# A change to a kernel

A Trainium2 kernel in raw Bass. Each change is traced through the code before it is run; then its result is given, and at the end why.

## The inputs

From the reference program:

~~~python
kernel_name = 'mk_perceiver_d2_seqx_r2_5f44da'
~~~

The reference program's inputs, by name, type and shape:

~~~text
x: float32 [1, 256, 512]
ctx_1024: float32 [1, 25088, 512]
L0_xattn_W: float32 [512, 1024]
L0_xattn_b: float32 [512]
L0_attn_Wqkv: float32 [1536, 512]
L0_attn_bqkv: float32 [1536]
L0_attn_Wo: float32 [512, 512]
L0_attn_bo: float32 [512]
L0_ffn_gate_w: float32 [16, 512]
L0_ffn_gate_bias: float32 [16]
L0_ffn_w1: float32 [16, 384, 512]
L0_ffn_w2: float32 [16, 512, 384]
L0_ffn_w3: float32 [16, 384, 512]
L0_ffn_ws1: float32 [384, 512]
L0_ffn_ws2: float32 [512, 384]
L0_ffn_ws3: float32 [384, 512]
L1_xattn_Wq: float32 [512, 512]
L1_xattn_bq: float32 [512]
L1_xattn_Wk: float32 [512, 512]
L1_xattn_bk: float32 [512]
L1_xattn_Wv: float32 [512, 512]
L1_xattn_bv: float32 [512]
L1_xattn_Wo: float32 [512, 512]
L1_xattn_bo: float32 [512]
L1_attn_w_qkv: float32 [512, 1536]
L1_attn_b_qkv: float32 [1536]
L1_attn_w_o: float32 [512, 512]
L1_attn_b_o: float32 [512]
L1_ffn_gate_w: float32 [512, 8]
L1_ffn_gate_b: float32 [8]
L1_ffn_w1: float32 [8, 512, 2048]
L1_ffn_b1: float32 [8, 2048]
L1_ffn_w2: float32 [8, 2048, 512]
L1_ffn_b2: float32 [8, 512]
L1_ffn_ln_g: float32 [512]
L1_ffn_ln_b: float32 [512]
~~~

## The kernel

This version passes the check below. Parts that the changes do not touch are left out, as marked.

~~~python
from contextlib import ExitStack
import numpy as np
import concourse.bass as bass
from concourse import mybir
P = 128
F32 = mybir.dt.float32
F32R = mybir.dt.float32r
ALU = mybir.AluOpType
ACT = mybir.ActivationFunctionType
AX = mybir.AxisListType
D = 512
NC = 4
# ... lines 13 to 21 left out
SCALE = float(1.0 / np.sqrt(np.float32(32.0)))
NEG = -1.0e30
C_L0Q, C_L0K, C_L1XQ, C_L1XK, C_L1AQ, C_L1AK = 0, 4, 8, 12, 16, 20
# ... lines 25 to 34 stand in the diff
AHEAD = 2
V_FIRST = 9
# ... lines 37 to 40 left out
PASSES = ((0, 0), (0, 1), (1, 0))
# ... lines 42 to 47 left out
wkv_hi wv_dve wv_pool wk_pool sums early_hi early_lo early_mm early_out p1_mm x_bias mean_rhs mean_mm x_mean
bq_scaled qk_mm qk_out av_mm av_out x_abias sc_mm sc_max sc_exp sc_rcp scaled turn_mm turn_dve turn_act amix_mm amix_out ao_mm x_attn
f0_xs f0_xs_act f0_hi f0_lo f0_plo f0_up f0_silu f0_mul f0_hhi f0_hlo f0_dn f0_acc gate_mm gate_sig gate_comb
ctx_hi ctx_lo kp_mm k_hi k_lo kr_out kr_hi kr_lo q_mm q_out q_split vp_mm v_out s_mm s_max s_exp s_rcp vs mix_mm ot xo_mm x_xo x_xbias
f1_xs f1_xs_act f1_hi f1_lo f1_plo f1_up f1_gelu f1_hhi f1_hlo f1_dn f1_acc g1_mm g1_sub g1_exp g1_comb g1_turn g1_pt b2_mm b2_out f1_half x_lnb y_out
""".split()
# ... lines 54 to 64 stand in the diff
    def __init__(self, sem):
        self.sem, self.n = sem, 0
    def up(self, by=1):
        self.n += by
        return by
class Waits:
    def __init__(self, e, sems):
        self.e, self.sems, self.passed = e, sems, {}
    def wait_ge(self, name, value):
        name, before = COUNTED_ON.get(name, (name, 0))
        value += before
        if self.passed.get(name, 0) < value:
            self.passed[name] = value
            self.e.wait_ge(self.sems[name], value)
# ... lines 79 to 118 left out
def lo0(x, m):
    return ("f0_plo", m + 1) if x == 0 and m < 2 else ("f0_lo", 3 * x + m - 1)
# ... lines 121 to 135 stand in the diff
        def sb(name, shape, dt=F32, over=None):
            return (over or ctx).enter_context(nc.sbuf_tensor(name, shape, dt))
        X = sb("X", [P, 2, D])
        XT = sb("XT", [P, NC, 256])
        BI = sb("BI", [P, 4, D])
        BC = sb("BC", [P, 24])
        ident = sb("ident", [P, P])
# ... lines 143 to 150 left out
        small = sb("small", [P, 1024])
        PB = ctx.enter_context(nc.psum_tensor("PB", [P, 8, 512], F32))
        vscr = nc.dram_tensor("v_scr", (2 * NST, P, D), F32, kind="Internal").ap()
        def bank(b, o=0, n=512):
            return PB[:, b, o:o + n]
# ... lines 156 to 194 left out
        RW = sb("RW", [P, 3, 4096], over=ctx)
        WSA = sb("WSA", [P, 2, 2, 2048], F32R)
        AL = sb("AL", [P, 12288], over=life)
        life.close()
        WSB = sb("WSB", [P, 2, 2, 2048], F32R)
# ... lines 200 to 203 left out
        MS = sb("MS", [P, 1024])
# ... lines 205 to 207 left out
        XG = sb("XG", [P, 2, 2, NC, 256], F32R)
        PM = sb("PM", [P, 2, 2, 256], F32R)
# ... lines 210 to 221 stand in the diff
        VR = RAW[:, :, :].rearrange("p r f -> p (r f)").rearrange("p (r n) -> p r n", r=6)
        VKEPT = WF[:, 1].rearrange("p m f -> p (m f)").rearrange("p (r n) -> p r n", r=len(KEPT))
        def v_place(r):
            return VKEPT[:, r - KEPT.start] if r in KEPT else VR[:, ring_place(r) % 6]
        sums = small[:, 0:4 * NG]
        csum = small[:, 400:404]
        w0 = W0[:, :].rearrange("p (m c n) -> p m c n", m=2, c=NC)
        SBC = AR[:, 10240:10752].rearrange("p (c i) -> p c i", c=NC)
        class Attention:
            def __init__(self, u, W, A, PT, cq, ck, rv, ro, d_w, mask, blocks, roll):
                NB = len(blocks)
                self.u, self.cq, self.ck, self.rv, self.ro, self.d_w = u, cq, ck, rv, ro, d_w
# ... lines 234 to 269 left out
        WS1 = (WSA, WSB)
        lng, lnb = LN[:, 0], LN[:, 1]
        b2 = MS[0:8, 0:512]
        b1 = MS[:, 512:640]
# ... lines 274 to 276 left out
        comb1 = small[:, 80:96].rearrange("p (i n) -> p i n", i=2)
        lg1, rk1, t81 = (small[:, o:o + 16] for o in (112, 128, 144))
        US = XT[:, :, :].rearrange("p (r b) i -> p r (b i)", r=2)
        HFX = HF1[:, :, :].rearrange("p (r b) i -> p r (b i)", r=2)
        HSX = HS1[:, :, :, :].rearrange("p (r b) h i -> p r (b h i)", r=2).rearrange("p r (h f) -> p r h f", h=2)
# ... lines 282 to 286 left out
        def sync_program(e):
# ... lines 288 to 392 left out
            def load_piece(n):
                if n >= 3:
                    w.wait_ge(*lo1(n - 3, 0))
                e.dma_start(RW[:, n % 3, 0:2048], a["l1f"][n][:, 0:2048]).then_inc(S[f"d_p{n % 3}"], 16)
                if n >= 3:
# ... lines 398 to 423 stand in the diff
            e.dma_start(WL, a["l1a"]).then_inc(S["d_wl"], 16)
            load_piece(0)
            w.wait_ge("av_mm", 4)
            load_piece(1)
            e.dma_start(LN[:, :, :], a["lngb"].unsqueeze(0).to_broadcast([P, 2, D])).then_inc(S["d_ln"], 16)
            e.dma_start(b2, a["b2"]).then_inc(S["d_b2"], 16)
            e.dma_start(MS[:, 512:680], a["l1g"]).then_inc(S["d_b1"], 16)
# ... lines 431 to 451 stand in the diff
            w.wait_ge("d_out", 32)
        def tensor_program(e):
            w = Waits(e, S)
            def idle_products(n, b):
                for _ in range(n):
                    e.matmul(bank(b, 0, 128), ident[:, :], ident[:, :], start=True, stop=True)
            def turn_x(u, b=0, idle=(0, 0), ib=5):
                w.wait_ge("const", 1)
                for i in range(2):
                    idle_products(idle[i], ib)
                    w.wait_ge("ln_xn", 2 * u + i + 1)
                    for c in range(NC):
                        m = e.transpose(bank(b + c // 2, 256 * (c % 2) + 128 * i, 128),
                                        xns[u][:, i, 128 * c:128 * c + 128], ident[:, :])
# ... lines 466 to 471 left out
            def early_v(r, parts):
# ... lines 473 to 476 left out
                for z in parts:
                    xh, wh = PASSES[z]
# ... lines 479 to 658 left out
            def project_k(u, kb=4, steps=range(3 * NC)):
                q, ch = u // 4, u % 4
                w.wait_ge("ctx_lo", 2 * q + 2)
                for n in steps:
                    z, c = n // NC, n % NC
                    wh, xh = PASSES[z]
# ... lines 665 to 668 left out
            def project_v(n, part, cs=range(NC)):
# ... lines 670 to 679 left out
                xh, wh = PASSES[part]
# ... lines 681 to 780 left out
            def up1(n):
# ... lines 782 to 787 left out
                for z, (wh, xh) in enumerate(UP_PASSES):
                    if wh:
                        w.wait_ge(*lo1(pc, 0))
                    if xh:
                        w.wait_ge("f1_xs", 3)
                    w1 = WS1[pc % 2][:, 0, wh, :].rearrange("p (c n) -> p c n", c=NC)
                    for c in range(NC):
                        m = e.matmul(bank(n % 4, 0, 256), w1[:, c, 128 * f:128 * f + 128], XS1[:, xh, c, :],
                                     start=(z == 0 and c == 0), stop=(z == 2 and c == 3))
                m.then_inc(S["f1_up"], 1)
            def down1(n, i):
# ... lines 799 to 801 left out
                w.wait_ge(*lo1(pc, 1))
                for z, (hh, wh) in enumerate(PASSES):
                    w2 = WS1[pc % 2][:, 1, wh, :].rearrange("p (f n) -> p f n", f=4)
                    m = e.matmul(bank(4 + 2 * (x % 2) + i), HS1[:, n % 4, hh, 128 * i:128 * i + 128], w2[:, f, :],
                                 start=(fc == 0 and z == 0), stop=(fc == 15 and z == 2))
# ... lines 807 to 817 stand in the diff
                e.matmul(bank(7, 16, 8), ones, rk1[:, 0:8], start=True, stop=False)
                e.matmul(bank(7, 16, 8), ones, rk1[:, 8:16], start=False, stop=True).then_inc(S["r_mm"], 1)
            def gather(p, h, cc, b):
# ... lines 821 to 846 stand in the diff
                    m = e.matmul(bank(b, 256, 1), PM[:, p % 2, i, z].bitcast(F32), CWT[:, i, s:s + 1],
# ... lines 848 to 891 stand in the diff
            def scatter(s):
                w.wait_ge("pt_out", s + 1)
                if s == 0:
                    w.wait_ge("f1_acc", 2)
                for i in range(2):
                    for h in range(2):
                        w.wait_ge(("y_hi", "y_lo")[h], s + 1)
                        t = e.matmul(bank(4 + i), PTS[:, s % 2, 128 * i:128 * i + 128], YS[:, h, :],
                                     start=(s == 0 and h == 0), stop=(s == SLOTS - 1 and h == 1))
                    if i:
                        t.then_inc(S["y_sc"], 1)
                    elif s == SLOTS - 1:
                        t.then_inc(S["f1_half"], 1)
            for n in range(16):
# ... lines 906 to 913 left out
                    m.then_inc(S["g1_mm"], 1)
# ... lines 915 to 922 stand in the diff
                if n == 4:
                    w.wait_ge("g1_comb", 1)
# ... lines 925 to 932 stand in the diff
            for m in range(NQ + 3):
                if m < NQ:
# ... lines 935 to 949 stand in the diff
                elif m - 2 < NQ:
                    down(m - 2)
        def scalar_program(e):
            w = Waits(e, S)
            def move_xt(u):
                w.wait_ge("turned", 2 * u + 2)
                e.activation(XT[:, 2:4, :], bank(1).rearrange("p (c i) -> p c i", c=2), ACT.Copy).then_inc(S["xt_act"], 1)
            w.wait_ge("d_wkv", 16)
            for c in range(NC):
                z = slice(512 * c, 512 * c + 512)
                e.activation(WKV[:, 2, c, :], wraw[:, z], ACT.Copy).then_inc(S["wkv_hi"], 1)
# ... lines 961 to 1063 left out
            def k_hi(u):
                w.wait_ge("kp_mm", u + 1)
                e.activation(KHL[:, u // 2, 0, u % 2, :], bank(KBANK[u]), ACT.Identity,
                             bias=BC[:, C_L1XK + u:C_L1XK + u + 1]).then_inc(S["k_hi"], 1)
            def exps(k, half):
# ... lines 1069 to 1072 left out
                for s in (2 * half, 2 * half + 1):
                    m = e.activation(EE[:, b, s, :], bank(2 * (k % 2) + half, 256 * (s % 2), 256), ACT.Exp,
                                     bias=nm[:, b, s:s + 1], accum_out=su[:, b, s:s + 1])
# ... lines 1076 to 1086 left out
            def split1(n, h):
                src = RW[:, n % 3, 2048 * h:2048 * h + 2048]
                w.wait_ge(f"d_w{n % 3}" if h else f"d_p{n % 3}", 16 * (n // 3 + 1))
                if n >= 2:
                    w.wait_ge("f1_dn" if h else "f1_up", 4 * (n - 2) + 4)
                for p in range(2):
                    z = slice(1024 * p, 1024 * p + 1024)
                    e.activation(WS1[n % 2][:, h, 0, z], src[:, z], ACT.Copy).then_inc(S["f1_hi"], 1)
            def gelu(n):
                w.wait_ge("f1_up", n + 1)
                if n >= 4:
                    w.wait_ge("f1_hlo", n - 3)
                e.activation(HF1[:, n % 4, :], bank(n % 4, 0, 256), ACT.Gelu,
                             bias=b1[:, n:n + 1]).then_inc(S["f1_gelu"], 1)
# ... lines 1101 to 1104 left out
            e.activation(d[:, :, 0:256 - o], s[:, :, o:256], ACT.Copy).then_inc(S["xt_act"], 1)
            e.activation(d[:, :, 256 - o:256], s[:, :, 0:o], ACT.Copy).then_inc(S["xt_act"], 1)
# ... lines 1107 to 1143 stand in the diff
                    w.wait_ge("g1_sub", 1)
                    e.activation(t81, t81, ACT.Exp).then_inc(S["g1_exp"], 1)
                if n // 4 + 1 < NPC and n % 4 in (1, 2):
                    split1(n // 4 + 1, n % 4 - 1)
# ... lines 1148 to 1161 stand in the diff
            def moments(src, i):
                e.bn_stats(st[:, i, :], src[:, i, :]).then_inc(seq.sem, seq.up())
# ... lines 1164 to 1166 left out
                e.tensor_scalar(rstd[:, i:i + 1], mv[:, i, 1:2], 1e-5, None, ALU.add).then_inc(S["ln_var"], 1)
            def normalised(u, i):
                w.wait_ge("ln_rstd", 2 * u + i + 1)
                e.tensor_scalar(xns[u][:, i, :], X[:, i, :], mv[:, i, 0:1], rstd[:, i:i + 1],
                                ALU.subtract, ALU.mult).then_inc(S["ln_xn"], 1)
# ... lines 1172 to 1180 left out
            def early_out(r):
# ... lines 1182 to 1185 left out
                e.tensor_tensor(v_place(r), bank(5 + r % 3), BI[:, BSLOT[R_XV], :], ALU.add).then_inc(S["early_out"], 1)
            for n in range(NPAIR):
                w.wait_ge(f"d_c{n % 4}", 16 * (n // 4 + 1))
                e.tensor_reduce(
                    sums[:, 8 * n:8 * n + 8], AR[:, 2048 * (n % 4):2048 * (n % 4) + 2048].rearrange("p (g f) -> p g f", f=GT),
                    axis=AX.X, op=ALU.add).then_inc(S["sums"], 1)
# ... lines 1192 to 1224 left out
            def attention(A):
# ... lines 1226 to 1238 left out
                def maxima(c):
# ... lines 1240 to 1244 left out
                    for i in range(2):
                        z0, nz = A.rng[i][0], len(A.rng[i])
                        e.tensor_reduce(nm_a[:, c, :, i], A.SM[:, c, :, 128 * z0:128 * (z0 + nz)],
                                        axis=AX.X, op=ALU.max, negate=True).then_inc(S["sc_max"], 1)
# ... lines 1249 to 1329 left out
                e.tensor_tensor(HF[:, 1, k, :], HF[:, 0, k, :], bank(k, 256, 256), ALU.mult).then_inc(S["f0_mul"], 1)
# ... lines 1331 to 1333 left out
                e.tensor_copy(HS[:, x % 2, k, 0, :], HF[:, 1, k, :]).then_inc(S["f0_hhi"], 1)
# ... lines 1335 to 1447 left out
            def maxima(k, half):
                w.wait_ge("s_mm", 2 * k + half + 1)
                e.tensor_reduce(
                    nm[:, k % RING, 2 * half:2 * half + 2], bank(2 * (k % 2) + half).rearrange("p (s i) -> p s i", s=2),
                    axis=AX.X, op=ALU.max, negate=True).then_inc(S["s_max"], 1)
# ... lines 1453 to 1536 left out
            def logits_less_max():
                w.wait_ge("g1_mm", 1)
                w.wait_ge("d_b1", 16)
                e.tensor_tensor(l3, b3, gbb.unsqueeze(1).to_broadcast([P, 2, 8]), ALU.add).then_inc(seq.sem, seq.up())
                e.wait_ge(seq.sem, seq.n)
                e.tensor_scalar(lg1, lg1, 1.0 / 0.9, None, ALU.mult).then_inc(seq.sem, seq.up())
                e.wait_ge(seq.sem, seq.n)
                e.tensor_reduce(mxv, l3, axis=AX.X, op=ALU.max).then_inc(seq.sem, seq.up())
                e.wait_ge(seq.sem, seq.n)
                e.tensor_tensor(t3, l3, mxv.unsqueeze(2).to_broadcast([P, 2, 8]), ALU.subtract).then_inc(S["g1_sub"], 1)
            def kept_and_combined():
# ... lines 1548 to 1551 left out
                e.tensor_tensor(t81, t81, rk1, ALU.mult).then_inc(seq.sem, seq.up())
                e.wait_ge(seq.sem, seq.n)
                e.tensor_reduce(sv, t3, axis=AX.X, op=ALU.add).then_inc(seq.sem, seq.up())
                e.wait_ge(seq.sem, seq.n)
# ... lines 1556 to 1597 stand in the diff
                    for i in range(2):
# ... lines 1599 to 1637 stand in the diff
                e.tensor_scalar(YS[:, 0, :], bank(6 + s % 2), WC[:, s:s + 1], None, ALU.mult).then_inc(S["y_hi"], 1)
                w.wait_ge("y_hi", s + 1)
                e.scalar_tensor_tensor(out=YS[:, 1, :], in0=bank(6 + s % 2), scalar=WC[:, s:s + 1], in1=YS[:, 0, :].bitcast(F32),
                                       op0=ALU.mult, op1=ALU.subtract).then_inc(S["y_lo"], 1)
            for n in range(16):
# ... lines 1643 to 1645 left out
                if n == 2:
# ... lines 1647 to 1671 stand in the diff
                    rest_up(0)
            for m in range(NQ + 3):
# ... lines 1674 to 1698 stand in the diff
                else:
                    w.wait_ge("f1_half", 1)
                w.wait_ge("f1_acc", 2)
                e.tensor_tensor(ACC[:, i, :], ACC[:, i, :], bank(4 + i), ALU.add).then_inc(S["f1_acc"], 1)
            def y(i):
                w.wait_ge("ln_rstd", 13 + i)
                e.scalar_tensor_tensor(out=ACC[:, i, :], in0=ACC[:, i, :], scalar=mv[:, i, 0:1], in1=lng,
                                       op0=ALU.subtract, op1=ALU.mult).then_inc(seq.sem, seq.up())
                e.wait_ge(seq.sem, seq.n)
                w.wait_ge("x_lnb", i + 1)
                e.scalar_tensor_tensor(out=X[:, i, :], in0=ACC[:, i, :], scalar=rstd[:, i:i + 1], in1=X[:, i, :],
                                       op0=ALU.mult, op1=ALU.add).then_inc(S["y_out"], 1)
# ... lines 1711 to 1716 left out
        def gpsimd_program(e):
# ... lines 1718 to 1755 left out
                    e.tensor_tensor(d[1], src, d[0].bitcast(F32), ALU.subtract).then_inc(S["early_lo"], 1)
# ... lines 1757 to 1863 left out
            for n in range(16):
                w.wait_ge("f1_hhi", n + 1)
                e.tensor_tensor(HS1[:, n % 4, 1, :], HF1[:, n % 4, :], HS1[:, n % 4, 0, :].bitcast(F32),
                                ALU.subtract).then_inc(S["f1_hlo"], 1)
                if n in (5, 6):
# ... lines 1869 to 1881 stand in the diff
        @block.sync
        def _(e):
# ... lines 1884 to 1896 left out
def layout(inp):
# ... lines 1898 to 1911 left out
    w1 = np.concatenate([f["L0_ffn_w1"], f["L0_ffn_ws1"][None]])
    w2 = np.concatenate([f["L0_ffn_w2"], f["L0_ffn_ws2"][None]])
    w3 = np.concatenate([f["L0_ffn_w3"], f["L0_ffn_ws3"][None]])
    l0f = np.stack([flat(rows(w1[e].T), rows(w3[e].T), rows(w2[e].T)) for e in range(17)])
    l1f = []
# ... lines 1917 to 1950 left out
~~~

## The check

Each version is built for the chip and then run in the instruction-level simulator with its race detector on. The run must end, and the outputs must be finite and agree with the reference within bounds. A version can fail by a data race, a semaphore race, a deadlock, NaN or inf, wrong values, a read of memory that it has not written, or a refusal by the build. The simulator fills memory that was never written with NaN and refuses most reads of bytes that still belong to an earlier tile. The race detector takes semaphore waits and drains, with what follows from them, as order. Queue order serves between TensorE's matmuls and transposes, except in the row-tile case below; on another engine it does not order a compute instruction's write after an earlier compute instruction's read, whatever the distance. It also counts as data races, when nothing orders them, two engines on one PSUM bank and 32-partition quadrant, reads included; two matmuls from different row tiles of one tiling mode into one bank and quadrant; and two Pool instructions in which different Q7 cores both read or both write the same 16 partitions, the cores being counted from each operand's start partition. A wait on an engine's compute instruction covers its earlier compute instructions. Most reads of SBUF or PSUM bytes last written under another tensor's name are refused, padding included.

## Change 1, to the kernel above

~~~diff
--- before.py
+++ after.py
@@ -25,10 +25,24 @@
 R_L0X, R_L0V, R_L0O, R_XV, R_XO, R_AV, R_AO = range(7)
 BSLOT = [0, 1, 2, 3, 0, 1, 2]
 NPC = 4
+EXPERTS = 7
+SLOTS_OF = ((0, 1), (2,), (3, 4), (5,), (6, 7), (8,), (9,))
 SLOTS = 10
-OWN = 7
-NQ = 4 * SLOTS
+SEQ = [(s, x, q) for x in range(EXPERTS) for q in range(4) for s in SLOTS_OF[x]]
+NQ = len(SEQ)
+PIECES = 4 * EXPERTS
 PAIRS = SLOTS // 2
+PIECE_LAST = [max(m for m in range(NQ) if SEQ[m][1:] == (n // 4, n % 4)) for n in range(PIECES)]
+SLOT_FIRST = [min(m for m in range(NQ) if SEQ[m][0] == s) for s in range(SLOTS)]
+SLOT_LAST = [max(m for m in range(NQ) if SEQ[m][0] == s) for s in range(SLOTS)]
+GATHER = {SLOT_FIRST[2 * p] - 5 + z: (p, z // 2, z % 2) for p in range(1, PAIRS) for z in range(4)}
+PLACE = {SLOT_FIRST[2 * p] - 6: p for p in range(1, PAIRS)}
+TURN_PLACE = {SLOT_LAST[s] - 1: s for s in range(SLOTS)}
+RESULT = {SLOT_LAST[s] + 3: s for s in range(SLOTS)}
+CAST_UP = {PIECE_LAST[n - 2]: n for n in range(2, PIECES)}
+CAST_UP[-1] = 1
+CAST_DOWN = {PIECE_LAST[n - 2] + 3: n for n in range(2, PIECES)}
+CAST_DOWN.update({1: 0, 2: 1})
 LATE_V = {753: [(128, 0)], 755: [(128, 1)], 757: [(128, 2)], 761: [(129, 0)], 763: [(129, 1)], 765: [(129, 2)], 767: [(130, 0)], 768: [(130, 1)], 769: [(130, 2)], 771: [(131, 0)], 773: [(131, 1)], 775: [(131, 2)]}
 TURN_BANK = (4, 5, 0, 1)
 TURN_ACT = (0, 1, 9, 11, 13, 15)
@@ -54,11 +68,11 @@
 COUNTED_ON = {
     "d_w0": ("d_c1", 192), "d_w1": ("d_c2", 192), "d_w2": ("d_c3", 192), "d_b1o": ("d_g0", 16),
     "r_const": ("wv_pool", 1), "r_mm": ("p1_mm", 2), "r_tab": ("mean_rhs", 1), "r_place": ("wv_dve", 3),
-    "xt_hi": ("wkv_hi", 8), "xt_lo": ("f0_plo", 2), "ga_mm": ("gate_mm", 1), "ga_out": ("f0_acc", 34),
+    "r_cum": ("f0_acc", 34), "xt_hi": ("wkv_hi", 8), "xt_lo": ("f0_plo", 2), "ga_mm": ("gate_mm", 1), "ga_out": ("gate_sig", 1),
     "pt_mm": ("mean_mm", 1), "pt_out": ("x_mean", 2), "s1_hi": ("f0_hi", 51), "s1_lo": ("f0_lo", 49),
-    "s2_hi": ("f0_silu", 51), "s2_lo": ("f0_mul", 51), "s2_plo": ("f0_hlo", 51), "u_mm": ("f0_up", 51),
-    "u_out": ("f0_xs", 3), "t_mm": ("early_mm", 64), "h_gelu": ("f0_xs_act", 1), "h_hi": ("f0_hhi", 51),
-    "h_lo": ("early_lo", 32), "h_dn": ("f0_dn", 34), "y_hi": ("gate_comb", 1), "y_lo": ("early_out", 64),
+    "s2_hi": ("f0_silu", 51), "s2_lo": ("f0_mul", 51), "u_mm": ("f0_up", 51),
+    "u_out": ("early_hi", 32), "t_mm": ("early_mm", 64), "h_gelu": ("f0_xs_act", 1), "h_hi": ("f0_hhi", 51),
+    "h_lo": ("f0_xs", 3), "h_dn": ("f0_dn", 34), "y_hi": ("gate_comb", 1), "y_lo": ("early_out", 64),
     "y_sc": ("q_mm", 4),
 }
 class Tally:
@@ -121,15 +135,13 @@
 def lo1(n, h):
     return ("f1_plo", 2 * h + 2) if n == 0 else ("f1_lo", 4 * (n - 1) + 2 * h + 2)
 def before_up(m):
-    return ("f1_gelu", 13 + m) if m < 2 else ("u_out", m - 1)
+    return ("u_out", m) if m else ("f1_gelu", 13)
 def before_turn(m):
-    return ("f1_gelu", 15 + m) if m < 2 else ("h_gelu", m - 1)
+    return ("h_gelu", m) if m else ("f1_gelu", 14)
 def before_gelu(m):
     return ("f1_hlo", 14 + 2 * m) if m < 2 else ("h_lo", m - 1)
 def down_done(m):
     return ("f1_dn", 16 + 2 * m + 2) if m < 0 else ("h_dn", m + 1)
-def gathered(s):
-    return 4 + 2 * min(s, 2 * PAIRS - 2)
 def build(nc, a):
     ctx = ExitStack()
     with ctx:
@@ -210,12 +222,13 @@
         PTS = sb("PTS", [P, 2, 256], F32R)
         YS = sb("YS", [P, 2, D], F32R)
         KON = sb("KON", [P, 256])
+        CUM = sb("CUM", [P, 24])
         IO1 = sb("IO1", [P, P])
         RQ = sb("RQ", [P, 2, SLOTS])
         CWT = sb("CWT", [P, 2, SLOTS])
         WC = sb("WC", [P, SLOTS])
-        B1O = sb("B1O", [P, SLOTS - OWN, 16])
-        EI = sb("EI", [P, SLOTS - OWN], mybir.dt.int32)
+        B1O = sb("B1O", [P, EXPERTS, 16])
+        EI = sb("EI", [P, EXPERTS], mybir.dt.int32)
         S = {name: ctx.enter_context(nc.semaphore(name)) for name in SEMAPHORES}
         S.update((name, S[held]) for name, (held, _) in COUNTED_ON.items())
         wraw = WF[:, 0].rearrange("p m f -> p (m f)")[:, 0:2048]
@@ -398,26 +411,23 @@
                     w.wait_ge(*lo1(n - 3, 1))
                 e.dma_start(RW[:, n % 3, 2048:4096], a["l1f"][n][:, 2048:4096]).then_inc(S[f"d_w{n % 3}"], 16)
             expert = []
-            def slot_weights(m, h):
-                z = slice(2048 * h, 2048 * h + 2048)
-                if m // 4 < OWN:
-                    return a["l1f"][4 + m][:, z]
-                return a["l1f"][bass.ds(expert[m // 4 - OWN] * 4 + m % 4, 1), :, z].rearrange("o p f -> (o p) f")
-            def load_up(m):
-                n = 4 + m
-                if m < 3:
-                    w.wait_ge(*lo1(n - 3, 0))
+            def slot_weights(n, h):
+                return a["l1f"][bass.ds(expert[n // 4] * 4 + n % 4, 1), :, 2048 * h:2048 * h + 2048].rearrange("o p f -> (o p) f")
+            def load_up(n):
+                if n % 4 == 0:
+                    expert.append(e.value_load(EI[0:1, n // 4:n // 4 + 1], min_val=0, max_val=7))
+                    e.dma_start(B1O[:, n // 4, :], a["l1g"][:, bass.ds(expert[n // 4] * 16, 16)]).then_inc(S["d_b1o"], 16)
+                if n < 3:
+                    w.wait_ge(*lo1(n + 1, 0))
                 else:
-                    w.wait_ge("s1_lo", 2 * (m - 3) + 2)
-                e.dma_start(RW[:, n % 3, 0:2048], slot_weights(m, 0)).then_inc(S[f"d_p{n % 3}"], 16)
-            def load_down(m):
-                n = 4 + m
-                if m < 3:
-                    w.wait_ge(*lo1(n - 3, 1))
+                    w.wait_ge("s1_lo", 2 * (n - 3) + 2)
+                e.dma_start(RW[:, (4 + n) % 3, 0:2048], slot_weights(n, 0)).then_inc(S[f"d_p{(4 + n) % 3}"], 16)
+            def load_down(n):
+                if n < 3:
+                    w.wait_ge(*lo1(n + 1, 1))
                 else:
-                    w.wait_ge("s2_lo", m - 2)
-                    w.wait_ge("s2_plo", m - 2)
-                e.dma_start(RW[:, n % 3, 2048:4096], slot_weights(m, 1)).then_inc(S[f"d_w{n % 3}"], 16)
+                    w.wait_ge("s2_lo", 2 * (n - 3) + 2)
+                e.dma_start(RW[:, (4 + n) % 3, 2048:4096], slot_weights(n, 1)).then_inc(S[f"d_w{(4 + n) % 3}"], 16)
             w.wait_ge("d_s1", 256 * NPAIR)
             e.dma_start(WO[:, :, :], a["l1x"][:, 2048:4096].rearrange("p (c n) -> p c n", c=NC)).then_inc(S["d_wo"], 16)
             w.wait_ge("vp_mm", v_count(NT - 1))
@@ -431,21 +441,16 @@
             w.wait_ge("ao_mm", 4)
             load_piece(2)
             load_piece(3)
+            w.wait_ge("r_tab", 1)
             load_up(0)
             load_up(1)
             load_down(0)
+            load_down(1)
             load_up(2)
-            load_down(1)
-            load_up(3)
-            for m in range(NQ - 2):
-                if m + 4 == 4 * OWN:
-                    w.wait_ge("r_tab", 1)
-                    for o in range(SLOTS - OWN):
-                        expert.append(e.value_load(EI[0:1, o:o + 1], min_val=0, max_val=7))
-                        e.dma_start(B1O[:, o, :], a["l1g"][:, bass.ds(expert[o] * 16, 16)]).then_inc(S["d_b1o"], 16)
-                if m + 4 < NQ:
-                    load_up(m + 4)
-                load_down(m + 2)
+            for n in range(3, PIECES):
+                load_up(n)
+                load_down(n - 1)
+            load_down(PIECES - 1)
             for i in range(2):
                 w.wait_ge("y_out", i + 1)
                 e.dma_start(a["out"][:, i, :], X[:, i, :]).then_inc(S["d_out"], 16)
@@ -807,11 +812,10 @@
                 if i:
                     m.then_inc(S["f1_dn"], 1)
             def route():
-                w.wait_ge("b2_out", 2)
                 w.wait_ge("g1_comb", 1)
                 w.wait_ge("r_const", 1)
                 upto, ones = KON[:, 0:128], KON[:, 128:256]
-                e.matmul(bank(6, 0, 128), ones, upto, start=True, stop=True)
+                e.matmul(bank(6, 256, 128), ones, upto, start=True, stop=True)
                 e.matmul(bank(7, 0, 8), upto, rk1[:, 0:8], start=True, stop=True)
                 e.matmul(bank(7, 8, 8), upto, rk1[:, 8:16], start=True, stop=False)
                 e.matmul(bank(7, 8, 8), ones, rk1[:, 0:8], start=False, stop=True)
@@ -821,26 +825,24 @@
                 w.wait_ge("r_place", p + 1)
                 w.wait_ge(("xt_hi", "xt_lo")[h], 2)
                 if p == 0:
-                    w.wait_ge("r_tab", 1)
+                    w.wait_ge("b2_out", 2)
                     if h:
                         w.wait_ge("ga_out", cc + 1)
                 else:
-                    s = 2 * (p - 1) + h
-                    w.wait_ge("ga_out", gathered(s) + cc)
-                    if s:
-                        w.wait_ge("y_lo", s)
+                    w.wait_ge("f1_gelu", 15)
+                    w.wait_ge("ga_out", 4 * p + 2 * h + cc)
                 for c in (2 * cc, 2 * cc + 1):
                     for i in range(2):
                         m = e.matmul(bank(b, 256 * (c % 2), 256), XTK[:, h, i, 128 * c:128 * c + 128], PM[:, p % 2, i, :],
                                      start=(i == 0), stop=(i == 1))
                 m.then_inc(S["ga_mm"], 1)
             def turn_place(s):
-                p, b = s // 2, 6 + (s + 1) % 2
+                p, b = s // 2, 3
                 z = slice(128 * (s % 2), 128 * (s % 2) + 128)
                 w.wait_ge("r_place", p + 1)
-                w.wait_ge("ga_out", gathered(s + 1))
+                w.wait_ge("f1_gelu", 16)
                 if s:
-                    w.wait_ge("y_lo", s)
+                    w.wait_ge("pt_out", s)
                 for i in range(2):
                     e.transpose(bank(b, 128 * i, 128), PM[:, p % 2, i, z].bitcast(F32), ident[:, :])
                 for i in range(2):
@@ -848,44 +850,43 @@
                                  start=(i == 0), stop=(i == 1))
                 m.then_inc(S["pt_mm"], 1)
             def up(m):
-                s, q = m // 4, m % 4
-                p = s // 2
+                s, x, q = SEQ[m]
+                p, n = s // 2, 4 * x + q
                 w.wait_ge(*before_up(m))
-                w.wait_ge("s1_hi", 2 * m + 2)
+                w.wait_ge("s1_hi", 2 * n + 2)
                 w.wait_ge("ga_out", 4 * p + 2)
-                w1 = [WS1[m % 2][:, 0, h, :].rearrange("p (c n) -> p c n", c=NC) for h in range(2)]
+                w1 = [WS1[n % 2][:, 0, h, :].rearrange("p (c n) -> p c n", c=NC) for h in range(2)]
                 for z, (xh, wh) in enumerate(((0, 0), (1, 0), (0, 1))):
                     if xh:
                         w.wait_ge("ga_out", 4 * p + 4)
                     if wh:
-                        w.wait_ge("s1_lo", 2 * m + 2)
+                        w.wait_ge("s1_lo", 2 * n + 2)
                     for c in range(NC):
-                        t = e.matmul(bank(m % 2), XG[:, p % 2, xh, c, 128 * (s % 2):128 * (s % 2) + 128], w1[wh][:, c, :],
+                        t = e.matmul(bank(0), XG[:, p % 2, xh, c, 128 * (s % 2):128 * (s % 2) + 128], w1[wh][:, c, :],
                                      start=(z == 0 and c == 0), stop=(z == 2 and c == 3))
                 t.then_inc(S["u_mm"], 1)
             def turn(m):
                 w.wait_ge(*before_turn(m))
                 w.wait_ge("u_out", m + 1)
                 for k in range(4):
-                    t = e.transpose(bank(2 + m % 2, 128 * k, 128), US[:, m % 2, 128 * k:128 * k + 128], ident[:, :])
+                    t = e.transpose(bank(1, 128 * k, 128), US[:, m % 2, 128 * k:128 * k + 128], ident[:, :])
                 t.then_inc(S["t_mm"], 1)
             def down(m):
-                s, q = m // 4, m % 4
+                s, x, q = SEQ[m]
+                n = 4 * x + q
                 w.wait_ge("h_hi", m + 1)
-                w.wait_ge("s2_hi", 2 * m + 2)
+                w.wait_ge("s2_hi", 2 * n + 2)
                 if q == 0:
-                    w.wait_ge("ga_out", gathered(s))
-                    if s:
-                        w.wait_ge("pt_out", s)
+                    w.wait_ge("ga_out", 4)
                     if s >= 2:
                         w.wait_ge("y_lo", s - 1)
-                w2 = [WS1[m % 2][:, 1, h, :].rearrange("p (f n) -> p f n", f=4) for h in range(2)]
+                w2 = [WS1[n % 2][:, 1, h, :].rearrange("p (f n) -> p f n", f=4) for h in range(2)]
                 for z, (hh, wh) in enumerate(PASSES):
                     if hh:
                         w.wait_ge("h_lo", m + 1)
                     for k in range(4):
                         if wh:
-                            w.wait_ge("s2_lo" if k < 2 else "s2_plo", m + 1)
+                            w.wait_ge("s2_lo", 2 * n + k // 2 + 1)
                         t = e.matmul(bank(6 + s % 2), HSX[:, m % 2, hh, 128 * k:128 * k + 128], w2[wh][:, k, :],
                                      start=(q == 0 and z == 0 and k == 0), stop=(q == 3 and z == 2 and k == 3))
                 t.then_inc(S["h_dn"], 1)
@@ -915,8 +916,6 @@
                 if n >= 2:
                     for i in range(2):
                         down1(n - 2, i)
-                if n == 8:
-                    route()
                 if n in (12, 13):
                     for cc in range(2):
                         gather(0, n - 12, cc, 6 + cc)
@@ -925,8 +924,10 @@
                     for i in range(2):
                         m = e.transpose(PB[0:8, 6, 128 * i:128 * i + 128], comb1[:, i, :], ident[:, :])
                     m.then_inc(S["g1_turn"], 1)
+                    route()
                 if n == 6:
                     w.wait_ge("g1_pt", 1)
+                    w.wait_ge("r_cum", 1)
                     w.wait_ge("d_b2", 16)
                     for i in range(2):
                         e.matmul(bank(6 + i), pT[:, i, :], b2, start=True, stop=True).then_inc(S["b2_mm"], 1)
@@ -935,15 +936,12 @@
                     up(m)
                 if 0 <= m - 1 < NQ:
                     turn(m - 1)
-                if m >= 6 and (m - 6) % 4 == 0:
-                    scatter((m - 6) // 4)
-                s = (m - 2) // 4
-                if m >= 2 and s < SLOTS:
-                    b = 6 + (s + 1) % 2
-                    if (m - 2) % 4 < 2 and s // 2 + 1 < PAIRS:
-                        gather(s // 2 + 1, s % 2, (m - 2) % 4, b)
-                    if (m - 2) % 4 == 2:
-                        turn_place(s)
+                if m in RESULT:
+                    scatter(RESULT[m])
+                if m in GATHER:
+                    gather(*GATHER[m], 2)
+                if m in TURN_PLACE:
+                    turn_place(TURN_PLACE[m])
                 if m < 2:
                     for i in range(2):
                         down1(14 + m, i)
@@ -1107,37 +1105,46 @@
             attention(attn[1])
             take_xt(5, XS1, "f1_xs")
             w.wait_ge("d_b1", 16)
-            def cast_up(m):
-                n = 4 + m
-                w.wait_ge(f"d_p{n % 3}", 16 * (n // 3 + 1))
-                if m < 2:
-                    w.wait_ge("f1_up", 12 + 4 * m)
+            def cast_up(n):
+                w.wait_ge(f"d_p{(4 + n) % 3}", 16 * ((4 + n) // 3 + 1))
+                if n < 2:
+                    w.wait_ge("f1_up", 12 + 4 * n)
                 else:
-                    w.wait_ge("u_mm", m - 1)
+                    w.wait_ge("u_mm", PIECE_LAST[n - 2] + 1)
                 for p in range(2):
                     z = slice(1024 * p, 1024 * p + 1024)
-                    e.activation(WS1[m % 2][:, 0, 0, z], RW[:, n % 3, z], ACT.Copy).then_inc(S["s1_hi"], 1)
-            def cast_down(m):
-                n = 4 + m
-                w.wait_ge(f"d_w{n % 3}", 16 * (n // 3 + 1))
-                if m < 2:
-                    w.wait_ge("f1_dn", 12 + 4 * m)
+                    e.activation(WS1[n % 2][:, 0, 0, z], RW[:, (4 + n) % 3, z], ACT.Copy).then_inc(S["s1_hi"], 1)
+            def cast_down(n):
+                w.wait_ge(f"d_w{(4 + n) % 3}", 16 * ((4 + n) // 3 + 1))
+                if n < 2:
+                    w.wait_ge("f1_dn", 12 + 4 * n)
                 else:
-                    w.wait_ge("h_dn", m - 1)
+                    w.wait_ge("h_dn", PIECE_LAST[n - 2] + 1)
                 for p in range(2):
                     z = slice(1024 * p, 1024 * p + 1024)
-                    e.activation(WS1[m % 2][:, 1, 0, z], RW[:, n % 3, 2048:4096][:, z], ACT.Copy).then_inc(S["s2_hi"], 1)
+                    e.activation(WS1[n % 2][:, 1, 0, z], RW[:, (4 + n) % 3, 2048:4096][:, z], ACT.Copy).then_inc(S["s2_hi"], 1)
+            def up_out(m):
+                w.wait_ge("u_mm", m + 1)
+                if m >= 2:
+                    w.wait_ge("t_mm", m - 1)
+                else:
+                    w.wait_ge("g1_sub", 1)
+                e.activation(US[:, m % 2, :], bank(0), ACT.Copy).then_inc(S["u_out"], 1)
             def slot_gelu(m):
-                s, q = m // 4, m % 4
+                s, x, q = SEQ[m]
                 w.wait_ge("t_mm", m + 1)
                 w.wait_ge(*before_gelu(m))
-                if s >= OWN:
-                    w.wait_ge("d_b1o", 16 * (SLOTS - OWN))
+                w.wait_ge("d_b1o", 16 * (x + 1))
                 for k in range(4):
                     f = 4 * q + k
-                    bias = b1[:, 16 * (s + 1) + f:16 * (s + 1) + f + 1] if s < OWN else B1O[:, s - OWN, f:f + 1]
-                    t = e.activation(HFX[:, m % 2, 128 * k:128 * k + 128], bank(2 + m % 2, 128 * k, 128), ACT.Gelu, bias=bias)
+                    t = e.activation(HFX[:, m % 2, 128 * k:128 * k + 128], bank(1, 128 * k, 128), ACT.Gelu, bias=B1O[:, x, f:f + 1])
                 t.then_inc(S["h_gelu"], 1)
+            def gather_out(p, h, cc, b):
+                w.wait_ge("ga_mm", 4 * p + 2 * h + cc + 1)
+                if p >= 2:
+                    w.wait_ge("u_mm", SLOT_LAST[2 * p - 3] + 1)
+                e.activation(XG[:, p % 2, h, 2 * cc:2 * cc + 2, :], bank(b).rearrange("p (c j) -> p c j", c=2),
+                             ACT.Copy).then_inc(S["ga_out"], 1)
             for n in range(16):
                 gelu(n)
                 if n == 2:
@@ -1148,14 +1155,22 @@
                 if n in (3, 4):
                     w.wait_ge("ln_xn", 12)
                     e.activation(XTK[:, 0, n - 3, :], XNM[:, n - 3, :], ACT.Copy).then_inc(S["xt_hi"], 1)
+                if n in (12, 13):
+                    for cc in range(2):
+                        gather_out(0, n - 12, cc, 6 + cc)
                 if n == 13:
                     cast_up(0)
             for m in range(-1, NQ + 1):
+                if m in CAST_DOWN:
+                    cast_down(CAST_DOWN[m])
+                if 0 <= m < NQ:
+                    up_out(m)
                 if 0 <= m - 1 < NQ:
-                    cast_down(m - 1)
                     slot_gelu(m - 1)
-                if m + 2 < NQ:
-                    cast_up(m + 2)
+                if m in GATHER:
+                    gather_out(*GATHER[m], 2)
+                if m in CAST_UP:
+                    cast_up(CAST_UP[m])
         def vector_program(e):
             w = Waits(e, S)
             seq = Tally(S["dve_seq"])
@@ -1556,42 +1571,52 @@
                 e.reciprocal(sv, sv).then_inc(seq.sem, seq.up())
                 e.wait_ge(seq.sem, seq.n)
                 e.tensor_tensor(comb1, t3, sv.unsqueeze(2).to_broadcast([P, 2, 8]), ALU.mult).then_inc(S["g1_comb"], 1)
-            NO = SLOTS - OWN
-            ov, before, key, num, no_f = (small[:, o:o + 7] for o in (176, 184, 192, 200, 208))
-            oh = small[:, 216:216 + 7 * NO].rearrange("p (o e) -> p o e", o=NO)
-            pick = small[:, 240:240 + 14 * NO].rearrange("p (i o e) -> p i o e", i=2, o=NO)
-            t77 = small[:, 288:337].rearrange("p (a b) -> p a b", a=7)
+            ov, before, rest, least, num = (small[:, o:o + 7] for o in (176, 184, 192, 200, 208))
+            t77, oh = (small[:, o:o + 49].rearrange("p (a b) -> p a b", a=7) for o in (216, 272))
+            pick = small[:, 328:328 + 98].rearrange("p (i o e) -> p i o e", i=2, o=7)
+            rk_x, wt_x = (small[:, o:o + 14].rearrange("p (i n) -> p i n", i=2) for o in (428, 444))
+            rk_o, wt_o = (small[:, o:o + 14].rearrange("p (i n) -> p i n", i=2) for o in (460, 476))
+            no_f = small[:, 492:499]
             lt3 = lt[:, :].rearrange("p (a b) -> p a b", a=16)
             rk3 = rk1.rearrange("p (i n) -> p i n", i=2)
-            oh4 = oh.unsqueeze(1).to_broadcast([P, 2, NO, 7])
+            oh4 = oh.unsqueeze(1).to_broadcast([P, 2, 7, 7])
             def done(m):
                 m.then_inc(seq.sem, seq.up())
                 e.wait_ge(seq.sem, seq.n)
             def ranks_in_experts():
                 w.wait_ge("r_mm", 1)
-                e.tensor_copy(IO1[:, :], bank(6, 0, 128)).then_inc(seq.sem, seq.up())
-                e.tensor_tensor(RQ[:, :, 0:OWN], bank(7, 0, 16).rearrange("p (i n) -> p i n", i=2)[:, :, 1:8], rk3[:, :, 1:8],
+                e.tensor_copy(IO1[:, :], bank(6, 256, 128)).then_inc(seq.sem, seq.up())
+                e.tensor_copy(CUM[:, :], bank(7, 0, 24)).then_inc(S["r_cum"], 1)
+                w.wait_ge("r_cum", 1)
+                e.tensor_tensor(rk_x, CUM[:, 0:16].rearrange("p (i n) -> p i n", i=2)[:, :, 1:8], rk3[:, :, 1:8],
                                 ALU.mult).then_inc(seq.sem, seq.up())
-                e.tensor_copy(CWT[:, :, 0:OWN], comb1[:, :, 1:8]).then_inc(seq.sem, seq.up())
-                done(e.tensor_scalar(ov, bank(7, 17, 7), 128.0, None, ALU.is_gt))
+                e.tensor_reduce(num, lt3[:, 0:7, :], axis=AX.X, op=ALU.add).then_inc(seq.sem, seq.up())
+                done(e.tensor_scalar(ov, CUM[:, 17:24], 128.0, None, ALU.is_gt))
                 done(e.tensor_tensor(t77, lt3[:, 0:7, 0:7], ov.unsqueeze(1).to_broadcast([P, 7, 7]), ALU.mult))
                 done(e.tensor_reduce(before, t77, axis=AX.X, op=ALU.add))
-                done(e.scalar_tensor_tensor(out=key, in0=before, scalar=1.0, in1=ov, op0=ALU.add, op1=ALU.mult))
-                for o in range(NO):
-                    e.tensor_scalar(oh[:, o, :], key, float(o + 1), None, ALU.is_equal).then_inc(seq.sem, seq.up())
-                done(e.tensor_reduce(num, lt3[:, 1:8, :], axis=AX.X, op=ALU.add))
-            def overflow_tables():
-                done(e.tensor_tensor(pick, oh4, RQ[:, :, 0:OWN].unsqueeze(2).to_broadcast([P, 2, NO, 7]), ALU.mult))
-                done(e.tensor_reduce(RQ[:, :, OWN:SLOTS], pick, axis=AX.X, op=ALU.add))
-                e.tensor_scalar(RQ[:, :, OWN:SLOTS], RQ[:, :, OWN:SLOTS], -128.0, None, ALU.add).then_inc(seq.sem, seq.up())
-                done(e.tensor_tensor(pick, oh4, CWT[:, :, 0:OWN].unsqueeze(2).to_broadcast([P, 2, NO, 7]), ALU.mult))
-                done(e.tensor_reduce(CWT[:, :, OWN:SLOTS], pick, axis=AX.X, op=ALU.add))
-                done(e.tensor_tensor(pick[:, 0], oh, num.unsqueeze(1).to_broadcast([P, NO, 7]), ALU.mult))
-                done(e.tensor_reduce(no_f[:, 0:NO], pick[:, 0], axis=AX.X, op=ALU.add))
-                e.tensor_copy(EI[:, :], no_f[:, 0:NO]).then_inc(S["r_tab"], 1)
+                done(e.tensor_tensor(rest, num, before, ALU.subtract))
+                e.tensor_scalar(least, rest, 2.0, 1.0, ALU.mult, ALU.add).then_inc(seq.sem, seq.up())
+                done(e.tensor_scalar(rest, rest, -2.0, 12.0, ALU.mult, ALU.add))
+                done(e.tensor_tensor(least, least, rest, ALU.min))
+                done(e.scalar_tensor_tensor(out=rest, in0=before, scalar=2.0, in1=least, op0=ALU.mult, op1=ALU.subtract))
+                done(e.tensor_tensor(rest, rest, ov, ALU.mult))
+                done(e.tensor_tensor(rest, rest, least, ALU.add))
+                done(e.tensor_tensor(oh, num.unsqueeze(2).to_broadcast([P, 7, 7]), rest.unsqueeze(1).to_broadcast([P, 7, 7]),
+                                     ALU.is_equal))
+                done(e.tensor_tensor(t77, oh, num.unsqueeze(1).to_broadcast([P, 7, 7]), ALU.mult))
+                done(e.tensor_reduce(no_f, t77, axis=AX.X, op=ALU.add))
+                e.tensor_scalar(EI[:, :], no_f, 1.0, None, ALU.add).then_inc(S["r_tab"], 1)
+            def slot_tables():
+                done(e.tensor_tensor(pick, oh4, rk_x.unsqueeze(2).to_broadcast([P, 2, 7, 7]), ALU.mult))
+                done(e.tensor_reduce(rk_o, pick, axis=AX.X, op=ALU.add))
+                done(e.tensor_tensor(pick, oh4, comb1[:, :, 1:8].unsqueeze(2).to_broadcast([P, 2, 7, 7]), ALU.mult))
+                done(e.tensor_reduce(wt_o, pick, axis=AX.X, op=ALU.add))
+                for x in range(EXPERTS):
+                    for z, s in enumerate(SLOTS_OF[x]):
+                        e.tensor_scalar(RQ[:, :, s:s + 1], rk_o[:, :, x:x + 1], -128.0 * z, None, ALU.add).then_inc(seq.sem, seq.up())
+                        e.tensor_copy(CWT[:, :, s:s + 1], wt_o[:, :, x:x + 1]).then_inc(seq.sem, seq.up())
+                e.wait_ge(seq.sem, seq.n)
             def place(p):
-                if p == 0:
-                    w.wait_ge("r_tab", 1)
                 if p >= 2:
                     w.wait_ge("pt_mm", 2 * (p - 2) + 2)
                 for z in range(2):
@@ -1599,39 +1624,34 @@
                         s = 2 * p + z
                         m = e.tensor_scalar(PM[:, p % 2, i, 128 * z:128 * z + 128], IO1[:, :], RQ[:, i, s:s + 1], None, ALU.is_equal)
                 m.then_inc(S["r_place"], 1)
-            def gather_out(p, h, cc, b):
-                w.wait_ge("ga_mm", 4 * p + 2 * h + cc + 1)
-                if p >= 2:
-                    w.wait_ge("u_mm", 8 * (p - 2) + 8)
-                e.tensor_copy(XG[:, p % 2, h, 2 * cc:2 * cc + 2, :], bank(b).rearrange("p (c j) -> p c j", c=2)).then_inc(S["ga_out"], 1)
             def place_out(s):
-                b = 6 + (s + 1) % 2
+                b = 3
                 w.wait_ge("pt_mm", s + 1)
                 if s >= 2:
                     w.wait_ge("y_sc", s - 1)
                 e.tensor_copy(PTS[:, s % 2, :], bank(b, 0, 256))
                 e.tensor_copy(WC[:, s:s + 1], bank(b, 256, 1)).then_inc(S["pt_out"], 1)
-            def rest_up(m):
+            def rest_up(n):
                 for p in range(2):
                     z = slice(1024 * p, 1024 * p + 1024)
-                    w.wait_ge("s1_hi", 2 * m + p + 1)
-                    e.tensor_tensor(WS1[m % 2][:, 0, 1, z], RW[:, (4 + m) % 3, z], WS1[m % 2][:, 0, 0, z].bitcast(F32),
+                    w.wait_ge("s1_hi", 2 * n + p + 1)
+                    e.tensor_tensor(WS1[n % 2][:, 0, 1, z], RW[:, (4 + n) % 3, z], WS1[n % 2][:, 0, 0, z].bitcast(F32),
                                     ALU.subtract).then_inc(S["s1_lo"], 1)
-            def rest_down(m):
-                w.wait_ge("s2_hi", 2 * m + 1)
-                e.tensor_tensor(WS1[m % 2][:, 1, 1, 0:1024], RW[:, (4 + m) % 3, 2048:3072], WS1[m % 2][:, 1, 0, 0:1024].bitcast(F32),
-                                ALU.subtract).then_inc(S["s2_lo"], 1)
-            def up_out(m):
-                w.wait_ge("u_mm", m + 1)
-                if m >= 2:
-                    w.wait_ge("t_mm", m - 1)
-                e.tensor_copy(US[:, m % 2, :], bank(m % 2)).then_inc(S["u_out"], 1)
+            def rest_down(n):
+                for p in range(2):
+                    z = slice(1024 * p, 1024 * p + 1024)
+                    w.wait_ge("s2_hi", 2 * n + p + 1)
+                    e.tensor_tensor(WS1[n % 2][:, 1, 1, z], RW[:, (4 + n) % 3, 2048:4096][:, z], WS1[n % 2][:, 1, 0, z].bitcast(F32),
+                                    ALU.subtract).then_inc(S["s2_lo"], 1)
             def slot_hidden(m):
                 w.wait_ge("h_gelu", m + 1)
                 w.wait_ge(*down_done(m - 2))
                 e.tensor_copy(HSX[:, m % 2, 0, :], HFX[:, m % 2, :]).then_inc(S["h_hi"], 1)
+                w.wait_ge("h_hi", m + 1)
+                e.tensor_tensor(HSX[:, m % 2, 1, :], HFX[:, m % 2, :], HSX[:, m % 2, 0, :].bitcast(F32),
+                                ALU.subtract).then_inc(S["h_lo"], 1)
             def result(s):
-                w.wait_ge("h_dn", 4 * s + 4)
+                w.wait_ge("h_dn", SLOT_LAST[s] + 1)
                 w.wait_ge("pt_out", s + 1)
                 if s:
                     w.wait_ge("y_sc", s)
@@ -1647,25 +1667,21 @@
                     ranks(rk1, lg1, 8, 2)
                 if n == 3:
                     kept_and_combined()
-                if n == 5:
-                    w.wait_ge("g1_turn", 1)
+                if n == 4:
+                    w.wait_ge("r_mm", 1)
                     e.tensor_copy(pT, PB[0:8, 6, 0:256].rearrange("p (i n) -> p i n", i=2)).then_inc(S["g1_pt"], 1)
-                if n == 6:
+                    ranks_in_experts()
+                if n == 7:
                     for i in range(2):
                         w.wait_ge("b2_mm", i + 1)
                         e.tensor_copy(ACC[:, i, :], bank(6 + i)).then_inc(S["b2_out"], 1)
                 if n == 8:
-                    ranks_in_experts()
-                if n == 10:
-                    overflow_tables()
+                    slot_tables()
                 if n == 11:
                     place(0)
                     w.wait_ge("d_ln", 16)
                     for i in range(2):
                         e.tensor_tensor(X[:, i, :], X[:, i, :], lnb, ALU.add).then_inc(S["x_lnb"], 1)
-                if n in (12, 13):
-                    for cc in range(2):
-                        gather_out(0, n - 12, cc, 6 + cc)
                 if n // 4 + 1 < NPC and n % 4 in (1, 2):
                     split1(n // 4 + 1, n % 4 - 1)
                 if n == 14:
@@ -1674,25 +1690,18 @@
                 if m == 2:
                     for i in range(2):
                         add1(0, i)
-                if m >= 6 and (m - 6) % 4 == 0:
-                    result((m - 6) // 4)
-                if m + 1 < NQ:
-                    rest_up(m + 1)
-                if 0 <= m - 1 < NQ:
-                    rest_down(m - 1)
-                if m < NQ:
-                    up_out(m)
-                if m % 8 == 1 and m // 8 + 1 < PAIRS:
-                    place(m // 8 + 1)
-                s = (m - 2) // 4
-                if m >= 2 and s < SLOTS:
-                    b = 6 + (s + 1) % 2
-                    if (m - 2) % 4 < 2 and s // 2 + 1 < PAIRS:
-                        gather_out(s // 2 + 1, s % 2, (m - 2) % 4, b)
-                    if (m - 2) % 4 == 2:
-                        place_out(s)
+                if m in RESULT:
+                    result(RESULT[m])
+                if m - 1 in CAST_UP:
+                    rest_up(CAST_UP[m - 1])
+                if m in CAST_DOWN:
+                    rest_down(CAST_DOWN[m])
+                if m in PLACE:
+                    place(PLACE[m])
                 if 0 <= m - 1 < NQ:
                     slot_hidden(m - 1)
+                if m in TURN_PLACE:
+                    place_out(TURN_PLACE[m])
             def add_slots(i):
                 if i:
                     w.wait_ge("y_sc", SLOTS)
@@ -1869,13 +1878,6 @@
                     w.wait_ge("xt_hi", n - 4)
                     e.tensor_tensor(XTK[:, 1, n - 5, :], XNM[:, n - 5, :], XTK[:, 0, n - 5, :].bitcast(F32),
                                     ALU.subtract).then_inc(S["xt_lo"], 1)
-            for m in range(NQ):
-                w.wait_ge("s2_hi", 2 * m + 2)
-                e.tensor_tensor(WS1[m % 2][:, 1, 1, 1024:2048], RW[:, (4 + m) % 3, 3072:4096],
-                                WS1[m % 2][:, 1, 0, 1024:2048].bitcast(F32), ALU.subtract).then_inc(S["s2_plo"], 1)
-                w.wait_ge("h_hi", m + 1)
-                e.tensor_tensor(HSX[:, m % 2, 1, :], HFX[:, m % 2, :], HSX[:, m % 2, 0, :].bitcast(F32),
-                                ALU.subtract).then_inc(S["h_lo"], 1)
             for i in range(2):
                 rstd_of(6, i)
         block = ctx.enter_context(nc.Block())
~~~

### Trace

1. Hunks in order.
 - Tables: `SEQ`, `PIECES` = 28, `GATHER`, `PLACE`, `TURN_PLACE`, `RESULT`, `CAST_UP`, `CAST_DOWN` replace the fixed four pieces per slot.
 - `COUNTED_ON`: `r_cum`, `ga_out`, `u_out` and `h_lo` get new homes; `s2_plo` goes.
 - `before_up`, `before_turn`: one bank each instead of two. `gathered` goes.
 - SBUF: `CUM` is new; `B1O` and `EI` hold 7 experts.
 - Sync: every slot weight is loaded through `expert`, with one `B1O` DMA per expert.
 - Tensor: `route`, `gather` (for p = 1 to 4), `turn_place`, `up`, `turn`, `down` use banks 6/7, 2, 3, 0, 1 and 6/7.
 - Scalar: takes over `up_out` and `gather_out`; casts go by piece.
 - Vector: new tables, `slot_tables`, and both halves of `rest_down` and `h_lo`.
 - Pool: its slot loop goes.

2. Tables by hand. `SLOT_FIRST` = 0,1,8,12,13,20,24,25,32,36 and `SLOT_LAST` = 6,7,11,18,19,23,30,31,35,39, so NQ = 40. `GATHER` covers m = 3-6 (p=1), 8-11 (p=2), 19-22 (p=3), 27-30 (p=4). `PLACE` = 2,7,18,26. `TURN_PLACE` = 5,6,10,17,18,22,29,30,34,38. `RESULT` = 9,10,14,21,22,26,33,34,38,42. The last is m = 42, and `range(NQ + 3)` reaches 42. `CAST_DOWN` ends at 37 + 3 = 40, which `range(-1, NQ + 1)` reaches. No key collides within a table.

3. Shared counts. `h_lo` moves to Vector on `("f0_xs", 3)`, the place where Vector's `u_out` stood. `r_cum` takes Vector's old `ga_out` place on `f0_acc`. `ga_out` goes to `gate_sig` and `u_out` to `early_hi`, both now incremented by Scalar. The earlier incrementers of those two are in left-out lines, so nothing is claimed about them beyond the fit of the names.

4. Does `route` break bank 6 or 7? At n = 4 it follows the transposes into `PB[0:8, 6, 0:256]` and writes columns 256-383. Vector waits `r_mm` 1 before reading `pT`, `IO1` and `CUM`, so no PE write is in flight there. The `b2` products wait `g1_pt` and `r_cum`. `r_cum` comes on the copy of bank 7, after the `IO1` copy, and a wait on an engine's compute instruction covers its earlier compute instructions. `CUM` columns 0-23 are all written by the four groups. Closed.

5. Expert order values. With no overflow, `rest` is r = 0..6, so `min(2r+1, 12-2r)` = 1,3,5,6,4,2,0, a permutation. Overflowing experts take 2*before = 0,2,4, the two-slot positions in `SLOTS_OF`. With k of them r stops at 6-k, so the values 0,2,.. stay free. `EI` adds 1, since the seven are experts 1 to 7. Closed.

6. Early slot banks. `up(0)` waits `f1_gelu` 13 (n = 12 freed bank 0); `turn(0)` waits 14 (bank 1). `gather` p = 1 waits 15 (bank 2); `turn_place` waits 16 (bank 3). `up(m)` then waits `u_out` m, and `turn(m)` waits `h_gelu` m. Each bank is free when rewritten.

7. Deadlock? Scalar m: `cast_down`, `up_out(m)`, `slot_gelu(m-1)`, `gather_out`, `cast_up`.
 - m = 1: `cast_down(0)` needs `f1_dn` 12; `up_out(1)` needs `up(1)`, which needs `u_out` 1 from m = 0.
 - m = 4: `cast_down(2)` needs `h_dn` 2; `down(1)` is issued at PE m = 3.
 - m = 11: `cast_up(9)` needs `load_up(9)`, behind `load_down(8)`, which needs `s2_lo` of piece 5, made at Vector m = 10.
 - m = 40: `cast_down(27)` needs `h_dn` 38, `down(37)` at PE m = 39.
 `down` of slot 4 at PE m = 15 needs `y_lo` 3 from `result(2)` at m = 14; slot 9 at m = 38 needs `y_lo` 8 from `result(7)` at m = 34. No cycle shows.

8. Reuse of `XG`, `PM`, `PTS`. `gather_out` p = 2 waits `u_mm` 8, p = 3 waits 19, p = 4 waits 24: the last readers of slots 1, 3 and 5. `place(3)` waits `pt_mm` 4, given by `turn_place(3)` at m = 17. `place_out(5)` at m = 22 waits `y_sc` 4, given by `scatter(3)` at m = 21. Closed.

9. Weight DMAs. `d_p` and `d_w` rotate over three semaphores. `load_up(n)` waits `s1_lo` of piece n-3, whose casts waited for that same semaphore's previous DMA. No two DMAs on one of them are in flight together. Closed.

10. Is `d_b1o` treated the same way? `load_up(n)` with `n % 4 == 0` issues `e.dma_start(B1O[:, n // 4, :], ...).then_inc(S["d_b1o"], 16)`, before its own wait on `s1_lo`. All seven use `d_g0`, from 16 upward. The removed reader waited for the sum of all: `16 * (SLOTS - OWN)`. The new one waits for a part: `w.wait_ge("d_b1o", 16 * (x + 1))`, for x = 0 the raw value 32.

11. Can the second `B1O` DMA be in flight at that wait? Sync reaches `load_up(4)` after `load_up(3)` (raw `s1_lo` count of piece 0) and `load_down(2)` (`lo1(3, 1)`). Piece 0 is split by `cast_up(0)` at n = 13 and `rest_up(0)` at n = 14. Neither waits on `d_b1o`. The first wait on it is `slot_gelu(0)` at Scalar m = 1, so expert 1's DMA is issued with no wait on `d_b1o` saying that expert 0's has landed.

12. Does queue order save it? The Trainium skill's DMA page says that up to 16 engines each post +1 as they finish, that completion is not FIFO per issuing engine, and that two in-flight DMAs sharing one semaphore can pass a partial threshold early. So, if nothing else orders the two transfers, 32 can be made up of increments from both. The same question stands at x = 1: expert 2's DMA sits at `load_up(8)`, behind `load_down(6)` and the `s1_lo` of piece 4. That piece is split at m = 5/6, before `slot_gelu(8)` at m = 9. By then `slot_gelu(0)` has waited for 32, but nothing has waited for 48.

13. Could a fault come sooner? `CUM`, `EI` and the tables are written before their reads: `r_tab` guards `EI`, and `slot_tables` ends on a sequence wait before `place(0)`. Printed SBUF growth is small (`CUM` 96 bytes, `B1O` +256). If the two DMAs are unordered, the `B1O[:, 0]` read is left unordered too, but what breaks first is the wait.

14. Weighing: banks, reuse and loop order close. The one open point is the partial wait on `d_b1o` shared by DMAs that no wait of Sync on `d_b1o` separates. The program structure fixes it whatever the data. The forecast is a semaphore race at `slot_gelu(0)`. What remains for a pass is that the detector takes these same-queue DMAs as ordered.

Verdict before the run: it fails with a semaphore race (chance of passing: 21 in 100).

### Result

The version passed the check. It also gave the right result on a Trainium2 chip.

## Why change 1 passed

A near version failed with a data race:

~~~text
PsumBankConflict: PSUM bank conflict (core 0): DVE READ(PB) and the earlier PE WRITE(PB) both use PSUM bank 6, partitions 0-31, and nothing orders them: the earlier instruction is PE instruction #13042 and engine DVE is only synchronized with PE instructions through #13041.
Prior Instruction I-19340 :  PE Matmult wait:S[wv_pool]>=2 out=[dt.float32@PB_set+3328:[[4096, 128], [1, 128]]] in=[dt.float32@KON_set:[[256, 128], [1, 128]], dt.float32@KON_set+128:[[256, 128], [1, 128]]] start_tensor_calc=True stop_tensor_calc=True tile_size=(128, 128) tile_position=(0, 0) 
[cut]
~~~

From that version to this one:

~~~diff
--- before.py
+++ after.py
@@ -1669,5 +1669,5 @@
                     kept_and_combined()
                 if n == 4:
-                    w.wait_ge("g1_turn", 1)
+                    w.wait_ge("r_mm", 1)
                     e.tensor_copy(pT, PB[0:8, 6, 0:256].rearrange("p (i n) -> p i n", i=2)).then_inc(S["g1_pt"], 1)
                     ranks_in_experts()
~~~

The easiest break was PSUM bank 6 at `n == 4`. `route()` now runs right after the transposes into `PB[0:8, 6, 0:256]`, and its first matmul, `e.matmul(bank(6, 256, 128), ones, upto, ...)`, writes other columns of that bank. Vector then copies `pT` from bank 6.

In the near version Vector waited for `g1_turn`, which sits on the second transpose. Its message shows the gap. The prior write is at PB offset 3328 = 6 × 512 + 256, and its inputs are `KON`, so it is `route()`'s first matmul, PE #13042. Vector is synchronized only through #13041. Disjoint columns do not help: one engine's write and another's read conflict by bank and 32-partition quadrant. The check, the message and the Trainium skill's PSUM page all say this.

`w.wait_ge("r_mm", 1)` waits on the last matmul of `route()`. That covers #13042 and the transposes before it, so `pT`, `IO1` and `CUM` are all read after them. `route()` needs `g1_comb`, which Vector gives at `n == 3`, so the longer wait closes no cycle. The next bank 6 writes wait for `g1_pt` and `r_cum`. In the slot loop, `before_up` and `before_turn` keep the single banks 0 and 1 apart.

The trace in hindsight. From the facts of steps 10 to 12, steps 13 and 14 forecast that `w.wait_ge("d_b1o", 16 * (x + 1))` would fail as a semaphore race, and that was false. The ordering facts recount correctly: `load_up(4)` can issue the second `B1O` transfer before `slot_gelu(0)` has passed 32. What was assumed is that this is enough for a race, although an increment that the wait did not count is also safe when it is ordered after the increments that the wait counted. The pass shows it raised nothing here. The trace did not settle whether the second transfer's increments are ordered after the first's, and being on one queue does not by itself order them. The DMA page's warning about a shared semaphore still stands on the chip for two DMAs in flight together. One correct chip run does not remove it, and the passing version has that wait.

Step 7 misquoted one order: `load_up(9)` follows `load_down(7)`, which needs `s2_lo` of piece 4. `load_down(8)` comes after it. The conclusion of no cycle stands. Step 4 miscounted as well: `CUM` columns 0-23 come from three matmul groups in bank 7, and the fourth group of `route()` writes bank 6. All 24 columns are still written. Step 4 closed the real risk but step 14 did not name it as the riskiest access.

To carry over. When a matmul group is moved next to transposes in the same PSUM bank, check that the other engine's read waits for the last TensorE write to that bank and quadrant, or that the moved group waits for the read, even where the columns differ. Keep a DMA-semaphore weakness taken from a skill page apart from what the checker is known to report.
